# A change to a kernel

A Trainium2 kernel in raw Bass. Each change is traced through the code before it is run; then its result is given, and at the end why.

## The inputs

From the reference program:

~~~python
kernel_name = 'mk_conv_seq_d1_conv_nchw256_r4_8aa79f'
~~~

The reference program's inputs, by name, type and shape:

~~~text
x: float32 [16, 64, 16, 16]
L0_conv_norm1_g: float32 [64]
L0_conv_norm1_b: float32 [64]
L0_conv_in_w: float32 [192, 64]
L0_conv_in_b: float32 [192]
L0_conv_out_w: float32 [64, 64]
L0_conv_out_b: float32 [64]
L0_conv_proj_w: float32 [64, 64]
L0_conv_proj_b: float32 [64]
L0_conv_norm2_g: float32 [64]
L0_conv_norm2_b: float32 [64]
L0_conv_fc1_w: float32 [256, 64]
L0_conv_fc1_b: float32 [256]
L0_conv_fc2_w: float32 [64, 256]
L0_conv_fc2_b: float32 [64]
~~~

## The kernel

This version passes the check below. Parts that the changes do not touch are left out, as marked.

~~~python
from contextlib import ExitStack
import numpy as np
import concourse.bass as bass
from concourse import mybir
F32 = mybir.dt.float32
BF16 = mybir.dt.bfloat16
ALU = mybir.AluOpType
ACT = mybir.ActivationFunctionType
AX = mybir.AxisListType
B, C, HH, WW = 16, 64, 16, 16
WIN, SHIFT = 8, 4
HEADS = 8
D = C // HEADS
HIDDEN = 4 * C
EPS = 1e-6
P = 128
TOK = HH * WW
TILES = B // 2
L = WIN * WIN
BLK = TOK // P
GRP = BLK * 2
SLOTS = 4
RG = SLOTS * D
M2 = HIDDEN // P
STEP = 2 * TOK
STEPS = TILES // 2
ALL = TILES * TOK
QB = 4
VB = 5
AHEAD = 3
NV = 10
B1, BQK, QS, BV, OUTB, PROJB, B2, FC2B, FC1B = 0, 1, 2, 3, 4, 5, 6, 7, 8
E_VEC = 0
E_SEL = E_VEC + NV
E_SPREAD = E_SEL + 4
E_ONES = E_SPREAD + 8
E_SLOT = E_ONES + 2
E_ROW = E_SLOT + SLOTS
E_G1 = E_ROW + 2
E_IN = E_G1 + 2
EARLY = E_IN + 3 * C
LATE = HIDDEN + M2 * C + 2 * P + C
def swin_block_kernel(nc, x_tok_d, x_ch_d, early_d, ident_d, late_d, out_d):
    ctx = ExitStack()
    with ctx:
        def sb(name, shape, dtype=F32):
            return ctx.enter_context(nc.sbuf_tensor(name, shape, dtype))
        def bank(name, n=1):
            return ctx.enter_context(nc.psum_tensor(name, [P, n, 512], F32))
        def sem(name):
            return ctx.enter_context(nc.semaphore(name))
# ... lines 52 to 54 left out
        ident_sb = sb("ident_sb", [P, P])
        ident = ident_sb[:]
        late = sb("late", [P, LATE])
        vec = early[:, E_VEC:E_VEC + NV]
        sel4 = early[:, E_SEL:E_SEL + 4]
        spread8 = early[:, E_SPREAD:E_SPREAD + 8]
        ones2 = early[:, E_ONES:E_ONES + 2]
        slot_mask = early[:, E_SLOT:E_SLOT + SLOTS]
        row_mask = early[:, E_ROW:E_ROW + 2]
        g1 = early[:, E_G1:E_G1 + 1]
        g2 = early[:, E_G1 + 1:E_G1 + 2]
        w_in_t = early[:, E_IN:EARLY]
        w_fc1_t = late[:, 0:HIDDEN]
        w_fc2_t = late[:, HIDDEN:HIDDEN + M2 * C]
        w_v_x = late[0:C, HIDDEN + M2 * C:HIDDEN + M2 * C + P]
        out_w_x = late[0:C, HIDDEN + M2 * C + P:HIDDEN + M2 * C + 2 * P]
        proj_w_t = late[0:C, HIDDEN + M2 * C + 2 * P:LATE]
        mean_w = sb("mean_w", [P, P])
        w_scaled = sb("w_scaled", [P, 3 * C])
        w_qkv = sb("w_qkv", [P, 3 * C])
        b_qk = sb("b_qk", [P, 1])
        b_v = sb("b_v", [P, 1])
        w_out = sb("w_out", [P, 2, C])
        b_out = sb("b_out", [P, 1])
        w_fc1_s = sb("w_fc1_s", [P, HIDDEN])
        w_fc1 = sb("w_fc1", [P, HIDDEN])
        b_fc1 = sb("b_fc1", [P, M2])
        minus_sel = sb("minus_sel", [P, 4, L], BF16)
        zeros = sb("zeros", [P, P])
        stats1 = sb("stats1", [P, 2, GRP, 6])
        mv1 = sb("mv1", [P, 2, GRP, 2])
        var1 = sb("var1", [P, 2, GRP])
        rstd1 = sb("rstd1", [P, 2, GRP])
        minus_half = sb("minus_half", [P, GRP])
        xhat = sb("xhat", [P, 2, TOK])
        xn = sb("xn", [P, 2, TOK])
        qk = sb("qk", [P, QB, 2, TOK])
        masked = sb("masked", [P, QB, SLOTS, 2, TOK])
        vz = sb("vz", [P, VB, 2, BLK, HEADS, 4 * D])
        row_max = sb("row_max", [P, 2, 32])
        max_t = sb("max_t", [P, 2, 32])
        max_x = sb("max_x", [P, 2, 2, TOK], BF16)
        probs = sb("probs", [P, 2, 1024])
        sums = sb("sums", [P, 16, 32])
        recip = sb("recip", [P, 16, 2])
        attn_tok = sb("attn_tok", [P, 16, 16])
        attn = sb("attn", [P, TOK])
        y_all = sb("y_all", [P, ALL])
        y_sq = sb("y_sq", [P, TOK])
        y_part = sb("y_part", [P, TOK])
        y_mean = sb("y_mean", [P, BLK, 2])
        y_msq = sb("y_msq", [P, BLK, 2])
        y_var = sb("y_var", [P, BLK, 2])
        rstd2 = sb("rstd2", [P, BLK, 2])
        rstd2_x = sb("rstd2_x", [P, 2, BLK, P])
        z_all = sb("z_all", [P, ALL])
        hidden = sb("hidden", [P, 2, M2, 2, STEP])
        result = sb("result", [P, 2, STEP])
        ps_s = bank("ps_s", 2)
        ps_t = bank("ps_t", 2)
        ps_m = bank("ps_m", 2)
        ps_u = bank("ps_u")
        ps_o = bank("ps_o")
        early_loaded = sem("early_loaded")
        ident_loaded = sem("ident_loaded")
        late_loaded = sem("late_loaded")
        xch_loaded = sem("xch_loaded")
        zeros_set = sem("zeros_set")
        half_set = sem("half_set")
        mean_w_set = sem("mean_w_set")
        masked_zeroed = [sem(f"masked_zeroed{i}") for i in range(QB)]
        vz_zeroed = sem("vz_zeroed")
        vz_zeroed_act = sem("vz_zeroed_act")
        vz_zeroed_dve = sem("vz_zeroed_dve")
        vz_set = sem("vz_set")
        bias_product_done = sem("bias_product_done")
        b_qk_made = sem("b_qk_made")
        w_in_scaled = sem("w_in_scaled")
        w_in_mean_done = sem("w_in_mean_done")
        w_qkv_made = sem("w_qkv_made")
        minus_sel_made = sem("minus_sel_made")
        late_products_done = sem("late_products_done")
        late_weights_made = sem("late_weights_made")
        w_fc1_scaled = sem("w_fc1_scaled")
        w_fc1_mean_done = sem("w_fc1_mean_done")
        w_fc1_made = sem("w_fc1_made")
        x_stats_done = sem("x_stats_done")
        x_moments_done = sem("x_moments_done")
        x_var_done = sem("x_var_done")
        x_rstd_done = sem("x_rstd_done")
        x_scaled = sem("x_scaled")
        x_first_var_done = sem("x_first_var_done")
# ... lines 147 to 189 left out
        XTOK = [(0, 1), (1, 2), (2, 4), (4, 8)]
        def bf16_high(ap):
            return ap.bitcast(BF16).rearrange("q (i b) -> q i b", b=2)[:, :, 1]
        def xtok_load(k):
            return next(i for i, (a, b) in enumerate(XTOK) if a <= k < b)
        def tile_ok(k):
            return 0 <= k < TILES
        def tokens(k):
            return slice(k * TOK, (k + 1) * TOK)
        def score_bank(k, w):
            return ps_t if k == 0 and w == 1 else ps_s
        def scores_t_bank(k, w):
            return ps_m if k >= TILES - 3 and w == 1 else ps_t
        SPLIT = (TILES - 5, TILES - 4)
        def store_parts(s):
            return [(0, STEP // 2), (STEP // 2, STEP)] if s == STEPS - 1 else [(0, STEP)]
        def spread_bank(k):
            if k < TILES - 4:
                return ps_m[:, 1, :]
            return (ps_u[:, 0, 0:], ps_u[:, 0, TOK:], ps_o[:, 0, 0:], ps_o[:, 0, TOK:])[k - TILES + 4]
        def fc1_bank(s, m):
            return (ps_s, ps_t, ps_m)[(2 * s + m) % 3]
        def fc2_bank(s, a=0):
            return ps_o if s == 2 else ps_m if a else ps_u
        block = ctx.enter_context(nc.Block())
        @block.sync
        def _(sp):
            def mask_heads(k, dst, src, done, heads=SLOTS):
                b = k % QB
                sp.wait_ge(qk_copied, k + 1)
                if k < QB:
                    sp.wait_ge(masked_zeroed[k], 1)
                else:
                    sp.wait_ge(scores_shifted, 2 * (k - QB) + 2)
                for h in range(heads):
                    sp.dma_start(masked[dst + h:dst + C:SLOTS, b, h], qk[src + h:src + C:SLOTS, b]).then_inc(done, 16)
            for i, (a, b) in enumerate(XTOK[:2]):
                sp.dma_start(x_tok[:, a * TOK:b * TOK], x_tok_d[:, a * TOK:b * TOK]).then_inc(xtok_loaded[i], 16)
            mask_heads(0, C, 0, q_masked[0], 2)
            for k in range(1, TILES):
                mask_heads(k, 0, C, k_masked[k % QB], 2 if k in (1, 2) else SLOTS)
                mask_heads(k, C, 0, q_masked[k % QB])
            for s in range(STEPS):
# ... lines 233 to 235 left out
            for s in range(STEPS):
                sp.wait_ge(stored[s], 16 * len(store_parts(s)))
        @block.tensor
        def _(pe):
            def warm_up(products, ps=ps_t):
                for _ in range(products):
                    nc.tensor.matmul(ps[:, 0, 0:P], zeros[:], zeros[:], start=True, stop=True)
            def x_transpose(k):
                if k == 0:
                    pe.wait_ge(x_first_scaled, 1)
                    pe.wait_ge(ident_loaded, 16)
                else:
                    pe.wait_ge(x_scaled, k)
                if k >= 1:
                    pe.wait_ge(v_copied, 2 * k)
                for n in range(BLK):
                    ins = nc.tensor.transpose(ps_m[:, 0, n * P:(n + 1) * P],
                                              xhat[:, k % 2, n * P:(n + 1) * P], ident)
                ins.then_inc(x_transposed, 1)
            def project_qk(k):
                pe.wait_ge(xn_copied, k + 1)
                if k >= 2 * AHEAD + 1:
                    pe.wait_ge(z_done, k - 2 * AHEAD)
                for w in range(2):
                    r = slice(C * w, C * w + C)
                    for s in range(2):
                        ins = nc.tensor.matmul(ps_m[C * s:C * s + C, w, 0:TOK], w_qkv[r, C * s:C * s + C],
                                               xn[r, k % 2, :], start=True, stop=True, tile_position=(C * w, C * s))
                ins.then_inc(qk_projected, 1)
            def project_v(k):
                if k == 0:
                    pe.wait_ge(qk_copied, 1)
                for n in range(BLK):
                    for w in range(2):
                        r = slice(C * w, C * w + C)
                        for u in range(2):
                            t = slice((2 * n + u) * L, (2 * n + u + 1) * L)
                            ins = nc.tensor.matmul(ps_m[C * u:C * u + C, w, TOK + n * C:TOK + (n + 1) * C],
                                                   xn[r, k % 2, t], w_qkv[r, 2 * C:3 * C],
                                                   start=True, stop=True, tile_position=(C * w, C * u))
                ins.then_inc(v_projected, 1)
            def project_qkv(k):
                project_qk(k)
                project_v(k)
            def score_unit(ps, base, stationary, k, w, n, g, u):
                b = k % QB
                r = base + RG * g
                t = slice((2 * n + u) * L, (2 * n + u + 1) * L)
                o = L * (u if base else u ^ g)
                return nc.tensor.matmul(ps[o:o + L, g, n * TOK:(n + 1) * TOK], qk[r:r + RG, b, w, t],
                                        masked[r:r + RG, b, :, w, t], start=(n == 0), stop=True,
                                        skip_group_check=True, tile_position=(r, o))
            def scores_ready(k, w):
                if k == 0:
# ... lines 290 to 297 left out
            def scores_t_ready(k, w):
# ... lines 299 to 304 left out
                if k + w >= 1 and scores_t_bank(k, w) is ps_t:
                    pe.wait_ge(probs_done, 2 * k + w - (k > TILES - 3))
                if scores_t_bank(k, w) is ps_m:
                    pe.wait_ge(z_done, k - 3)
                    if k == TILES - 3:
# ... lines 310 to 312 left out
            def scores(k, w):
                scores_ready(k, w)
                for n in range(BLK):
                    for g in range(2):
                        for u in range(2):
                            ins = score_unit(score_bank(k, w), 0, qk, k, w, n, g, u)
                ins.then_inc(scores_done, 1)
            def scores_both(k, w, j, v):
                scores_ready(k, w)
                scores_t_ready(j, v)
                for n in range(BLK):
                    for g in range(2):
                        for u in range(2):
                            ins = score_unit(ps_s, 0, qk, k, w, n, g, u)
                    if n == BLK - 1:
                        ins.then_inc(scores_done, 1)
                    for g in range(2):
                        for u in range(2):
                            score_unit(scores_t_bank(j, v), C, qk, j, v, n, g, u)
            def scores_t(j, w):
                scores_t_ready(j, w)
                for n in range(BLK):
                    for g in range(2):
                        for u in range(2):
                            score_unit(scores_t_bank(j, w), C, qk, j, w, n, g, u)
            def shift_scores(k, w):
# ... lines 339 to 341 left out
                for e in range(2):
                    for g in range(2):
                        for u in range(2):
                            r = L * (u ^ g)
                            t4 = scores_t_bank(k, w)[L * u:L * u + L, g, :].rearrange("q (c e i) -> q c e i", c=8, e=2)
                            ins = nc.tensor.matmul(t4[:, :, e, :], minus_sel[r:r + L, 2 * e + g, :],
                                                   max_x[r:r + L, k % 2, w, :].rearrange("q (c i) -> q c i", c=8),
                                                   start=False, stop=True, skip_group_check=True, tile_position=(r, L * u))
                ins.then_inc(scores_shifted, 1)
            def weigh_values(k, w):
                pe.wait_ge(probs_done, 2 * k + w + 1)
                if w == 0:
                    pe.wait_ge(v_copied, 2 * k + 2)
                    if k >= 1:
                        pe.wait_ge(sums_transposed, k)
                    if k in (0, VB - 1):
                        pe.wait_ge(vz_set, 4 if k else 2)
                u5 = ps_u[:, 0, :].rearrange("q (w n e g i) -> q w n e g i", w=2, n=BLK, e=2, g=2)
                for g in range(2):
                    for n in range(BLK):
                        for h in range(SLOTS):
                            c = ((g * BLK + n) * SLOTS + h) * L
                            ins = nc.tensor.matmul(u5[32 * h:32 * h + 32, w, n, :, g, :],
                                                   vz[:, k % VB, w, n, SLOTS * g + h, :], probs[:, w, c:c + L],
                                                   start=True, stop=True, tile_position=(0, 32 * h))
                ins.then_inc(values_weighed, 1)
            def project_out(k):
                pe.wait_ge(attn_done, k + 1)
                if k == 0:
                    pe.wait_ge(late_weights_made, 6)
                    pe.wait_ge(w_fc1_made, 1)
                if k >= 1:
                    pe.wait_ge(y_var_done, k)
                for u in range(2):
                    ins = nc.tensor.matmul(ps_o[C * u:C * u + C, 0, 0:TOK], w_out[:, u, :], attn[:],
                                           start=True, stop=True, tile_position=(0, C * u))
                ins.then_inc(out_projected, 1)
            def y_sum(k):
                pe.wait_ge(y_done, k + 1)
                pe.wait_ge(y_squared, k + 1)
                for w in range(BLK):
                    for s in range(2):
                        for j in range(2):
                            c = w * P + C * j
                            src = y_sq[:, c:c + C] if s else y_all[:, k * TOK + c:k * TOK + c + C]
                            ins = nc.tensor.matmul(ps_o[C * j:C * j + C, 0, 4 * w + 2 * s:4 * w + 2 * s + 2], src, ones2,
                                                   start=True, stop=True, tile_position=(0, C * j))
                ins.then_inc(y_summed, 1)
            def y_spread(k):
# ... lines 391 to 399 left out
                elif k == TILES - 2:
                    pe.wait_ge(y_var_done, TILES)
                for n in range(BLK):
                    ins = nc.tensor.transpose(spread_bank(k)[:, n * P:(n + 1) * P], rstd2_x[:, k % 2, n, :], ident)
                ins.then_inc(y_rstd_spread, 1)
            def fc1(s, m):
# ... lines 406 to 413 left out
                for w in range(2):
                    r = slice(C * w, C * w + C)
                    ins = nc.tensor.matmul(fc1_bank(s, m)[:, w, :], w_fc1[r, m * P:(m + 1) * P],
                                           z_all[r, s * STEP:(s + 1) * STEP],
# ... lines 418 to 434 left out
            def late_products_out():
                pe.wait_ge(late_loaded, 16)
                pe.wait_ge(b_qk_made, 1)
                nc.tensor.matmul(ps_o[:, 0, 0:C], out_w_x, proj_w_t, start=True, stop=True)
                for w in range(2):
                    nc.tensor.matmul(ps_o[C * w:C * w + C, 0, C:C + 1], proj_w_t, vec[0:C, OUTB:OUTB + 1],
                                     start=True, stop=True)
            def late_products_bias():
                for m in range(M2):
                    nc.tensor.matmul(ps_o[:, 0, C + 1 + m:C + 2 + m], w_fc1_t[0:C, m * P:(m + 1) * P],
                                     vec[0:C, B2:B2 + 1], start=True, stop=True)
                nc.tensor.matmul(ps_o[:, 0, C + 3:C + 4], w_v_x, vec[0:C, B1:B1 + 1],
                                 start=True, stop=True).then_inc(late_products_done, 1)
            def fc1_mean():
                pe.wait_ge(w_fc1_scaled, 1)
                pe.wait_ge(late_weights_made, 5)
                nc.tensor.matmul(ps_o[:, 0, TOK:2 * TOK], mean_w[:], w_fc1_s[:],
                                 start=True, stop=True).then_inc(w_fc1_mean_done, 1)
            def bias_of_v():
                pe.wait_ge(late_weights_made, 5)
                for w in range(2):
                    ins = nc.tensor.matmul(ps_o[C * w:C * w + C, 0, C + 4:C + 5], w_out[:, 0, :], b_v[:],
                                           start=True, stop=True)
                ins.then_inc(late_products_done, 1)
# ... lines 459 to 470 left out
            def slot(t):
                more = tile_ok(t + 1)
                if more:
                    scores_both(t + 1, 0, t, 0)
                else:
                    scores_t(t, 0)
                if t == 1:
                    x_transpose(AHEAD + 1)
                if t >= TILES - 2:
                    y_spread(t - AHEAD - 1)
                shift_scores(t, 0)
                if t == 1:
                    weigh_values(0, 1)
                if tile_ok(t + AHEAD):
                    project_qkv(t + AHEAD)
                if t >= 2:
                    weigh_values(t - 1, 1)
                    project_out(t - 2)
                if more:
                    scores_both(t + 1, 1, t, 1)
                else:
                    scores_t(t, 1)
                shift_scores(t, 1)
                if t == 1:
                    fc1_mean()
                    bias_of_v()
                if tile_ok(t + AHEAD + 1):
                    x_transpose(t + AHEAD + 1)
                if AHEAD <= t < TILES - 3:
                    y_spread(t - AHEAD)
                weigh_values(t, 0)
                if t >= 2:
                    y_sum(t - 2)
            pe.wait_ge(zeros_set, 1)
            warm_up(8)
            pe.wait_ge(early_loaded, 16)
            nc.tensor.matmul(ps_o[:, 0, 0:1], w_in_t[0:C, 0:2 * C], vec[0:C, B1:B1 + 1],
                             start=True, stop=True).then_inc(bias_product_done, 1)
            warm_up(3)
            pe.wait_ge(mean_w_set, 1)
            pe.wait_ge(w_in_scaled, 1)
            nc.tensor.matmul(ps_u[:, 0, 0:3 * C], mean_w[:], w_scaled[:],
                             start=True, stop=True).then_inc(w_in_mean_done, 1)
            warm_up(1)
            x_transpose(0)
            warm_up(2)
            pe.wait_ge(w_qkv_made, 1)
            project_qk(0)
            late_products_out()
            warm_up(2)
            project_v(0)
            scores(0, 0)
            x_transpose(1)
            scores(0, 1)
            project_qkv(1)
            warm_up(2, ps_u)
            first_slot()
            for t in range(1, TILES):
                slot(t)
# ... lines 530 to 551 left out
        def _(dve):
            def groups(ap):
                return ap.rearrange("q (n c) -> q n c", n=GRP)
            def ln1_stats(k):
                b = k % 2
                dve.wait_ge(xtok_loaded[xtok_load(k)], 16)
                if k >= 3:
                    dve.wait_ge(x_var_done, k - 2)
                for n in range(GRP):
                    c = k * TOK + n * C
                    nc.vector.bn_stats(stats1[:, b, n, :], x_tok[:, c:c + C]).then_inc(x_stats_done, 1)
                dve.wait_ge(x_stats_done, GRP * k + GRP)
                for n in range(GRP):
                    ins = nc.vector.bn_aggr(mv1[:, b, n, :], stats1[:, b, n, :])
                ins.then_inc(x_moments_done, 1)
            def ln1_var_first():
                dve.wait_ge(x_moments_done, 1)
                nc.vector.tensor_scalar(var1[:, 0, :], mv1[:, 0, :, 1], EPS, None, op0=ALU.add).then_inc(x_first_var_done, 1)
            def ln1_scale_first():
                dve.wait_ge(x_rstd_done, 1)
                nc.vector.tensor_tensor(groups(xhat[:, 0, :]), groups(x_tok[:, tokens(0)]),
                                        rstd1[:, 0, :].unsqueeze(2).to_broadcast([P, GRP, C]),
                                        op=ALU.mult).then_inc(x_first_scaled, 1)
            def find_max(k, w):
                dve.wait_ge(scores_done, 2 * k + w + 1)
                if k >= 1:
                    dve.wait_ge(max_transposed, 2 * k + w - 1)
                nc.vector.tensor_reduce(row_max[:, w, 0:16],
                                        score_bank(k, w)[:].rearrange("q g (h j) -> q (g h) j", j=L),
                                        axis=AX.X, op=ALU.max).then_inc(max_found, 1)
            def split_max(k, w):
                dve.wait_ge(max_found, 2 * k + w + 1)
                nc.vector.tensor_tensor(row_max[:, w, 16:32], row_max[:, w, 0:16], bf16_high(row_max[:, w, 0:16]),
                                        op=ALU.subtract).then_inc(max_split, 1)
            def transpose_max(k, w):
                dve.wait_ge(max_split, 2 * k + w + 1)
                if k >= 1:
                    dve.wait_ge(max_spread, 2 * k + w - 1)
                nc.vector.transpose(max_t[:, w, :], row_max[:, w, :]).then_inc(max_transposed, 1)
            def transpose_sums(k):
                dve.wait_ge(values_weighed, 2 * k + 2)
                if k >= 1:
                    dve.wait_ge(attn_scaled, k)
                nc.vector.transpose(sums[:].rearrange("q n r -> q (n r)"), ps_u[:, 0, :]).then_inc(sums_transposed, 1)
            def invert_sums(k):
                dve.wait_ge(sums_transposed, k + 1)
                nc.vector.reciprocal(recip[:], sums[:, :, 2 * D:2 * D + 2]).then_inc(recip_done, 1)
            def scale_attn(k):
                dve.wait_ge(recip_done, k + 1)
                if k >= 1:
                    dve.wait_ge(attn_done, k)
                nc.vector.tensor_tensor(attn_tok[:].rearrange("q n (u d) -> q n u d", u=2),
                                        sums[:, :, 0:2 * D].rearrange("q n (u d) -> q n u d", u=2),
                                        recip[:].unsqueeze(3).to_broadcast([P, 16, 2, D]),
                                        op=ALU.mult).then_inc(attn_scaled, 1)
            def transpose_attn(k):
                dve.wait_ge(attn_scaled, k + 1)
                if k >= 1:
                    dve.wait_ge(out_projected, k)
                nc.vector.transpose(attn[:], attn_tok[:].rearrange("q n e -> q (n e)")).then_inc(attn_done, 1)
            def residual(k):
                dve.wait_ge(out_projected, k + 1)
                if k == 0:
                    dve.wait_ge(xch_loaded, 16)
                    dve.wait_ge(late_weights_made, 6)
                nc.vector.scalar_tensor_tensor(y_all[:, tokens(k)], ps_o[:, 0, 0:TOK], b_out[:, 0:1], x_ch[:, tokens(k)],
                                               op0=ALU.add, op1=ALU.add).then_inc(y_done, 1)
            def ln2_var(k):
                o = ps_o[:, 0, 0:8].rearrange("q (n s w) -> q n s w", n=BLK, s=2)
                dve.wait_ge(y_summed, k + 1)
                if k >= TILES - 2:
# ... lines 623 to 629 left out
                nc.vector.scalar_tensor_tensor(y_var[:], o[:, :, 1, :], EPS, y_msq[:],
                                               op0=ALU.add, op1=ALU.subtract).then_inc(y_var_done, 1)
            def ln2_scale(k):
                dve.wait_ge(y_rstd_spread, k + 2 if k in (TILES - 4, TILES - 2) else k + 1)
                nc.vector.tensor_tensor(z_all[:, tokens(k)], y_all[:, tokens(k)], spread_bank(k)[:, 0:TOK],
                                        op=ALU.mult).then_inc(z_done, 1)
            def mask_k_first(w):
                if w == 0:
                    dve.wait_ge(qk_first_copied, 1)
                else:
                    dve.wait_ge(qk_copied, 1)
                for h in range(3):
                    ins = nc.vector.tensor_scalar(masked[0:C, 0, h, w], qk[C:P, 0, w], slot_mask[C:P, h:h + 1], None,
                                                  op0=ALU.mult)
                ins.then_inc(k_masked_dve, 1)
            def late_weights():
                dve.wait_ge(late_products_done, 1)
                for u in range(2):
                    nc.vector.tensor_scalar(w_out[:, u, :], ps_o[:, 0, 0:C], row_mask[:, u:u + 1], None,
                                            op0=ALU.mult).then_inc(late_weights_made, 1)
                nc.vector.tensor_tensor(b_fc1[:], ps_o[:, 0, C + 1:C + 1 + M2], vec[:, FC1B:FC1B + M2],
                                        op=ALU.add).then_inc(late_weights_made, 1)
                nc.vector.tensor_tensor(b_out[:], ps_o[:, 0, C:C + 1], vec[:, PROJB:PROJB + 1],
                                        op=ALU.add).then_inc(late_weights_made, 1)
                nc.vector.tensor_tensor(b_v[:], ps_o[:, 0, C + 3:C + 4], vec[:, BV:BV + 1],
                                        op=ALU.add).then_inc(late_weights_made, 1)
            def late_bias():
                dve.wait_ge(late_weights_made, 5)
                dve.wait_ge(late_products_done, 2)
                nc.vector.tensor_tensor(b_out[:], b_out[:], ps_o[:, 0, C + 4:C + 5], op=ALU.add).then_inc(late_weights_made, 1)
                dve.wait_ge(w_fc1_mean_done, 1)
                dve.wait_ge(w_fc1_scaled, 1)
                nc.vector.tensor_tensor(w_fc1[:], w_fc1_s[:], ps_o[:, 0, TOK:2 * TOK],
                                        op=ALU.subtract).then_inc(w_fc1_made, 1)
            def set_ones(first, last):
                v = vz[:, first:last].rearrange("q b w n h e -> q (b w n h) e")
                for u in range(2):
                    nc.vector.memset(v[L * u:L * u + L, :, 2 * D + u:2 * D + u + 1], 1.0).then_inc(vz_set, 1)
            def spread_max_dve(k, w):
                dve.wait_ge(max_transposed, 2 * k + w + 1)
                if k >= 2:
                    dve.wait_ge(scores_shifted, 2 * (k - 2) + w + 1)
                nc.vector.tensor_tensor(max_x[:, k % 2, w, :].rearrange("q (c i) -> q c i", c=8),
                                        bf16_high(max_t[:, w, :]).unsqueeze(1).to_broadcast([P, 8, 32]),
                                        spread8.unsqueeze(2).to_broadcast([P, 8, 32]),
                                        op=ALU.mult).then_inc(max_spread, 1)
            def mask_k_half(k):
                dve.wait_ge(qk_copied, k + 1)
                dve.wait_ge(masked_zeroed[k], 1)
                for h in (2, 3):
                    ins = nc.vector.tensor_scalar(masked[0:C, k, h], qk[C:P, k], slot_mask[C:P, h:h + 1], None,
                                                  op0=ALU.mult)
                ins.then_inc(k_masked_dve, 1)
            def finish(s):
                dve.wait_ge(y_done, 2 * s + 2)
                if s >= 2:
                    dve.wait_ge(stored[s - 2], 16)
                for i, (a, b) in enumerate(store_parts(s)):
                    dve.wait_ge(fc2_done, s + 1 + i)
                    nc.vector.scalar_tensor_tensor(result[:, s % 2, a:b], fc2_bank(s, a)[:, 0, a:b], vec[:, FC2B:FC2B + 1],
                                                   y_all[:, s * STEP + a:s * STEP + b],
                                                   op0=ALU.add, op1=ALU.add).then_inc(result_done, 1)
            def slot(t):
                if tile_ok(t - AHEAD):
                    ln2_var(t - AHEAD)
                if AHEAD < t < TILES - 2:
                    ln2_scale(t - AHEAD - 1)
                if tile_ok(t + 1):
                    find_max(t + 1, 0)
                if t >= TILES - 2:
                    ln2_scale(t - AHEAD - 1)
                if t == 0:
                    mask_k_half(2)
                if t >= 1 and tile_ok(t + AHEAD + 2):
                    ln1_stats(t + AHEAD + 2)
                if tile_ok(t - 1):
                    transpose_sums(t - 1)
                if tile_ok(t + 1):
                    split_max(t + 1, 0)
                if tile_ok(t - 2) and t - 2 not in SPLIT:
                    residual(t - 2)
                if tile_ok(t + 1):
                    transpose_max(t + 1, 0)
                if tile_ok(t - 1):
                    invert_sums(t - 1)
                if tile_ok(t + 1):
                    find_max(t + 1, 1)
                if tile_ok(t - 1):
                    scale_attn(t - 1)
                if tile_ok(t + 1):
                    split_max(t + 1, 1)
                if t == 0:
                    late_weights()
                if tile_ok(t + 1):
                    transpose_max(t + 1, 1)
                if t == 0:
                    dve.wait_ge(vz_zeroed, 2)
                    set_ones(VB - 1, VB)
                if tile_ok(t - 1):
                    transpose_attn(t - 1)
                if t == 1:
                    late_bias()
            nc.vector.memset(zeros[:], 0.0).then_inc(zeros_set, 1)
            nc.vector.memset(mean_w[:], 1.0 / P).then_inc(mean_w_set, 1)
            nc.vector.memset(masked[:, 0].rearrange("q h w t -> q (h w t)"), 0.0).then_inc(masked_zeroed[0], 1)
            nc.vector.memset(vz[:, 1].rearrange("q w n h e -> q (w n h e)"), 0.0).then_inc(vz_zeroed_dve, 1)
            ln1_stats(0)
            ln1_var_first()
            dve.wait_ge(early_loaded, 16)
            nc.vector.tensor_scalar(w_scaled[:, 0:C], w_in_t[:, 0:C], g1, float(D) ** -0.5,
                                    op0=ALU.mult, op1=ALU.mult)
            nc.vector.tensor_scalar(w_scaled[:, C:3 * C], w_in_t[:, C:3 * C], g1, None,
                                    op0=ALU.mult).then_inc(w_in_scaled, 1)
            ln1_stats(1)
            ln1_scale_first()
            dve.wait_ge(w_in_mean_done, 1)
            dve.wait_ge(w_in_scaled, 1)
            nc.vector.tensor_tensor(w_qkv[:], w_scaled[:], ps_u[:, 0, 0:3 * C], op=ALU.subtract).then_inc(w_qkv_made, 1)
            dve.wait_ge(bias_product_done, 1)
            nc.vector.tensor_scalar(b_qk[:], ps_o[:, 0, 0:1], vec[:, BQK:BQK + 1], vec[:, QS:QS + 1],
                                    op0=ALU.add, op1=ALU.mult).then_inc(b_qk_made, 1)
            ln1_stats(2)
            ln1_stats(3)
            mask_k_first(0)
            mask_k_first(1)
            find_max(0, 0)
            find_max(0, 1)
            split_max(0, 0)
            transpose_max(0, 0)
            spread_max_dve(0, 0)
# ... lines 760 to 763 left out
            ln1_stats(4)
            dve.wait_ge(vz_zeroed, 1)
            dve.wait_ge(vz_zeroed_dve, 1)
            dve.wait_ge(vz_zeroed_act, 2)
            set_ones(0, VB - 1)
            ln1_stats(5)
            for t in range(TILES):
# ... lines 771 to 789 left out
        def _(act):
            def copy_xn(k):
                act.wait_ge(x_transposed, k + 1)
                if k >= 2:
                    act.wait_ge(v_projected, k - 1)
                nc.scalar.activation(xn[:, k % 2, :], ps_m[:, 0, 0:TOK], ACT.Copy).then_inc(xn_copied, 1)
            def copy_qk(k):
                act.wait_ge(v_projected, k + 1)
                if k >= QB:
                    act.wait_ge(scores_shifted, 2 * (k - QB) + 2)
                nc.scalar.activation(qk[:, k % QB], ps_m[:, :, 0:TOK], ACT.Identity,
                                     bias=b_qk[:, 0:1]).then_inc(qk_copied, 1)
            def copy_qk_first():
                act.wait_ge(qk_projected, 1)
                act.wait_ge(b_qk_made, 1)
                for w in range(2):
                    nc.scalar.activation(qk[:, 0, w], ps_m[:, w, 0:TOK], ACT.Identity,
                                         bias=b_qk[:, 0:1]).then_inc(qk_copied if w else qk_first_copied, 1)
            def copy_v(k):
                act.wait_ge(v_projected, k + 1)
                if k in (0, VB - 1):
                    act.wait_ge(vz_zeroed, 2 if k else 1)
                elif k == 1:
                    act.wait_ge(vz_zeroed_dve, 1)
                elif k < VB:
                    act.wait_ge(vz_zeroed_act, k - 1)
                if k >= VB:
                    act.wait_ge(values_weighed, 2 * (k - VB) + 2)
                for u in range(2):
                    r = slice(L * u, L * u + L)
                    nc.scalar.activation(
                        vz[r, k % VB, :, :, :, D * u:D * u + D].rearrange("q w n h d -> q w (n h) d"),
                        ps_m[r, :, TOK:TOK + P].rearrange("q w (m d) -> q w m d", d=D),
                        ACT.Copy).then_inc(v_copied, 1)
            def exponentiate(k, w):
                act.wait_ge(scores_shifted, 2 * k + w + 1)
                if k >= 1:
                    act.wait_ge(values_weighed, 2 * (k - 1) + w + 1)
                nc.scalar.activation(probs[:, w, :], scores_t_bank(k, w)[:].rearrange("q g c -> q (g c)"), ACT.Exp).then_inc(probs_done, 1)
            def bias_y(k):
                act.wait_ge(out_projected, k + 1)
                if k > SPLIT[0]:
                    act.wait_ge(y_done, k)
                nc.scalar.activation(y_part[:], ps_o[:, 0, 0:TOK], ACT.Identity, bias=b_out[:, 0:1]).then_inc(y_part_done, 1)
            def square_y(k):
                act.wait_ge(y_done, k + 1)
                if k >= 1:
                    act.wait_ge(y_summed, k)
                nc.scalar.activation(y_sq[:], y_all[:, tokens(k)], ACT.Square).then_inc(y_squared, 1)
            def mask_k_first():
                act.wait_ge(qk_copied, 1)
                act.wait_ge(masked_zeroed[0], 1)
                for w in range(2):
                    nc.scalar.activation(masked[0:C, 0, 3, w], qk[C:P, 0, w], ACT.Copy,
                                         scale=slot_mask[C:P, 3:4]).then_inc(k_masked_act, 1)
            def mask_q_first(w):
                for h in (2, 3):
                    ins = nc.scalar.activation(masked[C:P, 0, h, w], qk[0:C, 0, w], ACT.Copy, scale=slot_mask[0:C, h:h + 1])
                ins.then_inc(q_masked_act, 1)
            def square_mean(k):
                act.wait_ge(y_summed, k + 1)
                if k >= 1:
                    act.wait_ge(y_var_done, k)
                nc.scalar.activation(y_msq[:], ps_o[:, 0, 0:8].rearrange("q (n s w) -> q n s w", n=BLK, s=2)[:, :, 0, :],
                                     ACT.Square).then_inc(y_msq_done, 1)
            def gelu(s, m):
                act.wait_ge(fc1_done, 2 * s + m + 1)
                if s == 0 and m == 0:
                    act.wait_ge(late_weights_made, 3)
                if s >= 2:
                    act.wait_ge(fc2_done, s - 1)
                nc.scalar.activation(hidden[:, s % 2, m], fc1_bank(s, m)[:], ACT.Gelu,
                                     bias=b_fc1[:, m:m + 1]).then_inc(gelu_done, 1)
            def slot(t):
                exponentiate(t, 0)
                if tile_ok(t + AHEAD):
                    copy_qk(t + AHEAD)
                    copy_v(t + AHEAD)
                if t - 2 in SPLIT:
                    bias_y(t - 2)
                if tile_ok(t - 2):
                    square_y(t - 2)
                exponentiate(t, 1)
                if tile_ok(t + AHEAD + 1):
                    copy_xn(t + AHEAD + 1)
                if tile_ok(t - 2):
                    square_mean(t - 2)
            act.dma_start(early[:], early_d).then_inc(early_loaded, 16)
            act.dma_start(ident_sb[:], ident_d).then_inc(ident_loaded, 16)
            for i, (a, b) in enumerate(XTOK[2:], 2):
                act.dma_start(x_tok[:, a * TOK:b * TOK], x_tok_d[:, a * TOK:b * TOK]).then_inc(xtok_loaded[i], 16)
                if i == 2:
                    act.dma_start(late[:], late_d).then_inc(late_loaded, 16)
            act.dma_start(x_ch[:], x_ch_d).then_inc(xch_loaded, 16)
            act.wait_ge(early_loaded, 16)
            nc.scalar.activation(minus_sel[:], sel4.unsqueeze(2).to_broadcast([P, 4, L]), ACT.Copy).then_inc(minus_sel_made, 1)
            act.wait_ge(zeros_set, 1)
            for b in (2, 3):
                nc.scalar.activation(vz[:, b].rearrange("q w n h e -> q (w n h e)"), zeros[:, 0:1].to_broadcast([P, 1024]),
                                     ACT.Copy).then_inc(vz_zeroed_act, 1)
            copy_xn(0)
            copy_qk_first()
            mask_k_first()
            copy_v(0)
            mask_q_first(0)
            copy_xn(1)
            mask_q_first(1)
            copy_qk(1)
            copy_v(1)
            act.wait_ge(late_loaded, 16)
            nc.scalar.activation(w_fc1_s[:], w_fc1_t, ACT.Copy, scale=g2).then_inc(w_fc1_scaled, 1)
            copy_xn(2)
            exponentiate(0, 0)
            copy_qk(2)
# ... lines 904 to 917 left out
            for s in range(2, STEPS):
                for m in range(M2):
                    gelu(s, m)
        @block.gpsimd
        def _(pool):
            def groups(ap):
                return ap.rearrange("q (n c) -> q n c", n=GRP)
            def ln1_rstd(k):
                b = k % 2
                if k == 0:
                    pool.wait_ge(x_first_var_done, 1)
                else:
                    pool.wait_ge(x_moments_done, k + 1)
                    nc.gpsimd.tensor_scalar(var1[:, b, :], mv1[:, b, :, 1], 1.0, EPS,
                                            op0=ALU.mult, op1=ALU.add).then_inc(x_var_done, 1)
                    pool.wait_ge(x_var_done, k)
                nc.gpsimd.tensor_tensor(rstd1[:, b, :], var1[:, b, :], minus_half[:], op=ALU.pow).then_inc(x_rstd_done, 1)
            def ln1_scale(k):
                b = k % 2
                pool.wait_ge(x_rstd_done, k + 1)
                if k >= 2:
                    pool.wait_ge(x_transposed, k - 1)
                nc.gpsimd.tensor_tensor(groups(xhat[:, b, :]), groups(x_tok[:, tokens(k)]),
                                        rstd1[:, b, :].unsqueeze(2).to_broadcast([P, GRP, C]),
                                        op=ALU.mult).then_inc(x_scaled, 1)
            def spread_max(k, w):
                pool.wait_ge(max_transposed, 2 * k + w + 1)
                if k >= 2:
                    pool.wait_ge(scores_shifted, 2 * (k - 2) + w + 1)
                nc.gpsimd.tensor_tensor(max_x[:, k % 2, w, :].rearrange("q (c i) -> q c i", c=8),
                                        bf16_high(max_t[:, w, :]).unsqueeze(1).to_broadcast([P, 8, 32]),
                                        spread8.unsqueeze(2).to_broadcast([P, 8, 32]),
                                        op=ALU.mult).then_inc(max_spread, 1)
            def ln2_rstd(k):
                pool.wait_ge(y_var_done, k + 1)
                if k >= 1:
                    pool.wait_ge(y_rstd_wide, k)
                nc.gpsimd.tensor_tensor(rstd2[:].rearrange("q n w -> q (n w)"), y_var[:].rearrange("q n w -> q (n w)"),
                                        minus_half[:], op=ALU.pow).then_inc(y_rstd_done, 1)
            def ln2_widen(k):
                pool.wait_ge(y_rstd_done, k + 1)
                if k >= 2:
                    pool.wait_ge(y_rstd_spread, k - 1)
                nc.gpsimd.tensor_scalar(rstd2_x[:, k % 2].rearrange("q w (u c) -> q w u c", u=2),
                                        rstd2[:].unsqueeze(3).to_broadcast([P, BLK, 2, C]), 1.0, None,
                                        op0=ALU.mult).then_inc(y_rstd_wide, 1)
            def residual(k):
                pool.wait_ge(y_part_done, k - SPLIT[0] + 1)
                nc.gpsimd.tensor_tensor(y_all[:, tokens(k)], y_part[:], x_ch[:, tokens(k)], op=ALU.add).then_inc(y_done, 1)
            def zero_values(b):
                nc.gpsimd.memset(vz[:, b].rearrange("q w n h e -> q (w n h e)"), 0.0).then_inc(vz_zeroed, 1)
            def slot(t):
                if t >= 1:
                    spread_max(t, 1)
                if tile_ok(t - AHEAD):
                    ln2_rstd(t - AHEAD)
                    ln2_widen(t - AHEAD)
                if tile_ok(t + 1):
                    spread_max(t + 1, 0)
                if tile_ok(t + AHEAD + 2):
                    ln1_rstd(t + AHEAD + 2)
                    ln1_scale(t + AHEAD + 2)
                if t - 2 in SPLIT:
                    residual(t - 2)
            def zero_masked(b):
                nc.gpsimd.memset(masked[:, b].rearrange("q h w t -> q (h w t)"), 0.0).then_inc(masked_zeroed[b], 1)
            nc.gpsimd.memset(minus_half[:], -0.5).then_inc(half_set, 1)
            zero_masked(1)
            zero_masked(2)
            zero_values(0)
            pool.wait_ge(half_set, 1)
            ln1_rstd(0)
            ln1_rstd(1)
            ln1_scale(1)
            pool.wait_ge(early_loaded, 16)
            ln1_rstd(2)
            ln1_scale(2)
            pool.wait_ge(max_found, 1)
            zero_masked(3)
            ln1_rstd(3)
            ln1_scale(3)
            zero_values(VB - 1)
            ln1_rstd(4)
            ln1_scale(4)
# ... lines 1002 to 1006 left out
def kernel(**inputs):
# ... lines 1008 to 1014 left out
    q = np.arange(P)
    ident = np.eye(P, dtype=f)
    row_ch = (q // D // 2 % 2 * SLOTS + q // 32) * D + q % D
    qk_ch = (q % C // 32 * SLOTS + q % SLOTS) * D + q % 32 // SLOTS
    slot_mask = np.zeros((P, SLOTS), f)
    slot_mask[q, q % SLOTS] = 1
    in_w = np.concatenate([a["in_w"][qk_ch[:C]], a["in_w"][C + qk_ch[:C]], a["in_w"][2 * C:]], 0)
    sel4 = np.zeros((P, 4), f)
    sel4[q, q // 32 % 2 * 2 + q % 16 // 8] = -1
    spread8 = np.zeros((P, 8), f)
    spread8[q, q % 8] = 1
    ones2 = np.zeros((P, 2), f)
    ones2[q, q // C] = 1.0 / C
    row_mask = np.zeros((P, 2), f)
    row_mask[q, q // D % 2] = 1
    def twice(v):
        return np.concatenate([v, v], 0)
# ... lines 1032 to 1044 left out
    for name, v in (("x_tok_d", x_tok), ("x_ch_d", x_ch), ("early_d", early), ("ident_d", ident), ("late_d", late)):
        arrays[name] = np.ascontiguousarray(v)
        args.append(nc.dram_tensor(name, v.shape, mybir.dt.from_np(v.dtype), kind="ExternalInput").ap())
    args.append(nc.dram_tensor("out_d", (P, ALL), F32, kind="ExternalOutput").ap())
# ... lines 1049 to 1054 left out
~~~

## The check

Each version is built for the chip and then run in the instruction-level simulator with its race detector on. The run must end, and the outputs must be finite and agree with the reference within bounds. A version can fail by a data race, a semaphore race, a deadlock, NaN or inf, wrong values, a read of memory that it has not written, or a refusal by the build. The simulator fills memory that was never written with NaN and refuses most reads of bytes that still belong to an earlier tile.

## Change 1, to the kernel above

~~~diff
--- before.py
+++ after.py
@@ -71,7 +71,9 @@
         proj_w_t = late[0:C, HIDDEN + M2 * C + 2 * P:LATE]
         mean_w = sb("mean_w", [P, P])
         w_scaled = sb("w_scaled", [P, 3 * C])
-        w_qkv = sb("w_qkv", [P, 3 * C])
+        w_qk = sb("w_qk", [P, 2 * C])
+        centre = sb("centre", [P, P])
+        w_v = sb("w_v", [P, P])
         b_qk = sb("b_qk", [P, 1])
         b_v = sb("b_v", [P, 1])
         w_out = sb("w_out", [P, 2, C])
@@ -90,7 +92,7 @@
         xn = sb("xn", [P, 2, TOK])
         qk = sb("qk", [P, QB, 2, TOK])
         masked = sb("masked", [P, QB, SLOTS, 2, TOK])
-        vz = sb("vz", [P, VB, 2, BLK, HEADS, 4 * D])
+        vz = sb("vz", [P, VB, BLK, 2, HEADS, 4 * D])
         row_max = sb("row_max", [P, 2, 32])
         max_t = sb("max_t", [P, 2, 32])
         max_x = sb("max_x", [P, 2, 2, TOK], BF16)
@@ -131,7 +133,11 @@
         b_qk_made = sem("b_qk_made")
         w_in_scaled = sem("w_in_scaled")
         w_in_mean_done = sem("w_in_mean_done")
-        w_qkv_made = sem("w_qkv_made")
+        w_qk_made = sem("w_qk_made")
+        centre_made = sem("centre_made")
+        w_v_zeroed = sem("w_v_zeroed")
+        w_v_centred = sem("w_v_centred")
+        w_v_made = sem("w_v_made")
         minus_sel_made = sem("minus_sel_made")
         late_products_done = sem("late_products_done")
         late_weights_made = sem("late_weights_made")
@@ -259,20 +265,18 @@
                 for w in range(2):
                     r = slice(C * w, C * w + C)
                     for s in range(2):
-                        ins = nc.tensor.matmul(ps_m[C * s:C * s + C, w, 0:TOK], w_qkv[r, C * s:C * s + C],
+                        ins = nc.tensor.matmul(ps_m[C * s:C * s + C, w, 0:TOK], w_qk[r, C * s:C * s + C],
                                                xn[r, k % 2, :], start=True, stop=True, tile_position=(C * w, C * s))
                 ins.then_inc(qk_projected, 1)
             def project_v(k):
                 if k == 0:
                     pe.wait_ge(qk_copied, 1)
+                    pe.wait_ge(w_v_made, 2)
                 for n in range(BLK):
-                    for w in range(2):
-                        r = slice(C * w, C * w + C)
-                        for u in range(2):
-                            t = slice((2 * n + u) * L, (2 * n + u + 1) * L)
-                            ins = nc.tensor.matmul(ps_m[C * u:C * u + C, w, TOK + n * C:TOK + (n + 1) * C],
-                                                   xn[r, k % 2, t], w_qkv[r, 2 * C:3 * C],
-                                                   start=True, stop=True, tile_position=(C * w, C * u))
+                    for u in range(2):
+                        t = slice((2 * n + u) * L, (2 * n + u + 1) * L)
+                        ins = nc.tensor.matmul(ps_m[C * u:C * u + C, n, TOK:TOK + P], xn[:, k % 2, t], w_v[:],
+                                               start=True, stop=True, tile_position=(0, C * u))
                 ins.then_inc(v_projected, 1)
             def project_qkv(k):
                 project_qk(k)
@@ -362,7 +366,7 @@
                         for h in range(SLOTS):
                             c = ((g * BLK + n) * SLOTS + h) * L
                             ins = nc.tensor.matmul(u5[32 * h:32 * h + 32, w, n, :, g, :],
-                                                   vz[:, k % VB, w, n, SLOTS * g + h, :], probs[:, w, c:c + L],
+                                                   vz[:, k % VB, n, w, SLOTS * g + h, :], probs[:, w, c:c + L],
                                                    start=True, stop=True, tile_position=(0, 32 * h))
                 ins.then_inc(values_weighed, 1)
             def project_out(k):
@@ -509,12 +513,15 @@
             warm_up(3)
             pe.wait_ge(mean_w_set, 1)
             pe.wait_ge(w_in_scaled, 1)
-            nc.tensor.matmul(ps_u[:, 0, 0:3 * C], mean_w[:], w_scaled[:],
+            nc.tensor.matmul(ps_u[:, 0, 0:2 * C], mean_w[:], w_scaled[:, 0:2 * C],
                              start=True, stop=True).then_inc(w_in_mean_done, 1)
+            pe.wait_ge(centre_made, 1)
+            nc.tensor.matmul(ps_s[:, 0, 0:C], centre[:], w_scaled[:, 2 * C:3 * C],
+                             start=True, stop=True).then_inc(w_v_centred, 1)
             warm_up(1)
             x_transpose(0)
             warm_up(2)
-            pe.wait_ge(w_qkv_made, 1)
+            pe.wait_ge(w_qk_made, 1)
             project_qk(0)
             late_products_out()
             warm_up(2)
@@ -662,7 +669,7 @@
                 nc.vector.tensor_tensor(w_fc1[:], w_fc1_s[:], ps_o[:, 0, TOK:2 * TOK],
                                         op=ALU.subtract).then_inc(w_fc1_made, 1)
             def set_ones(first, last):
-                v = vz[:, first:last].rearrange("q b w n h e -> q (b w n h) e")
+                v = vz[:, first:last].rearrange("q b n w h e -> q (b n w h) e")
                 for u in range(2):
                     nc.vector.memset(v[L * u:L * u + L, :, 2 * D + u:2 * D + u + 1], 1.0).then_inc(vz_set, 1)
             def spread_max_dve(k, w):
@@ -732,7 +739,7 @@
             nc.vector.memset(zeros[:], 0.0).then_inc(zeros_set, 1)
             nc.vector.memset(mean_w[:], 1.0 / P).then_inc(mean_w_set, 1)
             nc.vector.memset(masked[:, 0].rearrange("q h w t -> q (h w t)"), 0.0).then_inc(masked_zeroed[0], 1)
-            nc.vector.memset(vz[:, 1].rearrange("q w n h e -> q (w n h e)"), 0.0).then_inc(vz_zeroed_dve, 1)
+            nc.vector.memset(vz[:, 1].rearrange("q n w h e -> q (n w h e)"), 0.0).then_inc(vz_zeroed_dve, 1)
             ln1_stats(0)
             ln1_var_first()
             dve.wait_ge(early_loaded, 16)
@@ -740,11 +747,13 @@
                                     op0=ALU.mult, op1=ALU.mult)
             nc.vector.tensor_scalar(w_scaled[:, C:3 * C], w_in_t[:, C:3 * C], g1, None,
                                     op0=ALU.mult).then_inc(w_in_scaled, 1)
+            dve.wait_ge(ident_loaded, 16)
+            nc.vector.tensor_scalar(centre[:], ident, 1.0 / P, None, op0=ALU.subtract).then_inc(centre_made, 1)
             ln1_stats(1)
             ln1_scale_first()
             dve.wait_ge(w_in_mean_done, 1)
             dve.wait_ge(w_in_scaled, 1)
-            nc.vector.tensor_tensor(w_qkv[:], w_scaled[:], ps_u[:, 0, 0:3 * C], op=ALU.subtract).then_inc(w_qkv_made, 1)
+            nc.vector.tensor_tensor(w_qk[:], w_scaled[:, 0:2 * C], ps_u[:, 0, 0:2 * C], op=ALU.subtract).then_inc(w_qk_made, 1)
             dve.wait_ge(bias_product_done, 1)
             nc.vector.tensor_scalar(b_qk[:], ps_o[:, 0, 0:1], vec[:, BQK:BQK + 1], vec[:, QS:QS + 1],
                                     op0=ALU.add, op1=ALU.mult).then_inc(b_qk_made, 1)
@@ -799,6 +808,12 @@
                     act.wait_ge(scores_shifted, 2 * (k - QB) + 2)
                 nc.scalar.activation(qk[:, k % QB], ps_m[:, :, 0:TOK], ACT.Identity,
                                      bias=b_qk[:, 0:1]).then_inc(qk_copied, 1)
+            def make_w_v():
+                act.wait_ge(w_v_centred, 1)
+                act.wait_ge(w_v_zeroed, 1)
+                for w in range(2):
+                    r = slice(C * w, C * w + C)
+                    nc.scalar.activation(w_v[r, r], ps_s[r, 0, 0:C], ACT.Copy).then_inc(w_v_made, 1)
             def copy_qk_first():
                 act.wait_ge(qk_projected, 1)
                 act.wait_ge(b_qk_made, 1)
@@ -818,8 +833,8 @@
                 for u in range(2):
                     r = slice(L * u, L * u + L)
                     nc.scalar.activation(
-                        vz[r, k % VB, :, :, :, D * u:D * u + D].rearrange("q w n h d -> q w (n h) d"),
-                        ps_m[r, :, TOK:TOK + P].rearrange("q w (m d) -> q w m d", d=D),
+                        vz[r, k % VB, :, :, :, D * u:D * u + D].rearrange("q n w h d -> q n (w h) d"),
+                        ps_m[r, :, TOK:TOK + P].rearrange("q n (m d) -> q n m d", d=D),
                         ACT.Copy).then_inc(v_copied, 1)
             def exponentiate(k, w):
                 act.wait_ge(scores_shifted, 2 * k + w + 1)
@@ -885,9 +900,10 @@
             nc.scalar.activation(minus_sel[:], sel4.unsqueeze(2).to_broadcast([P, 4, L]), ACT.Copy).then_inc(minus_sel_made, 1)
             act.wait_ge(zeros_set, 1)
             for b in (2, 3):
-                nc.scalar.activation(vz[:, b].rearrange("q w n h e -> q (w n h e)"), zeros[:, 0:1].to_broadcast([P, 1024]),
+                nc.scalar.activation(vz[:, b].rearrange("q n w h e -> q (n w h e)"), zeros[:, 0:1].to_broadcast([P, 1024]),
                                      ACT.Copy).then_inc(vz_zeroed_act, 1)
             copy_xn(0)
+            make_w_v()
             copy_qk_first()
             mask_k_first()
             copy_v(0)
@@ -965,7 +981,7 @@
                 pool.wait_ge(y_part_done, k - SPLIT[0] + 1)
                 nc.gpsimd.tensor_tensor(y_all[:, tokens(k)], y_part[:], x_ch[:, tokens(k)], op=ALU.add).then_inc(y_done, 1)
             def zero_values(b):
-                nc.gpsimd.memset(vz[:, b].rearrange("q w n h e -> q (w n h e)"), 0.0).then_inc(vz_zeroed, 1)
+                nc.gpsimd.memset(vz[:, b].rearrange("q n w h e -> q (n w h e)"), 0.0).then_inc(vz_zeroed, 1)
             def slot(t):
                 if t >= 1:
                     spread_max(t, 1)
@@ -985,6 +1001,7 @@
             zero_masked(1)
             zero_masked(2)
             zero_values(0)
+            nc.gpsimd.memset(w_v[:], 0.0).then_inc(w_v_zeroed, 1)
             pool.wait_ge(half_set, 1)
             ln1_rstd(0)
             ln1_rstd(1)
~~~

### Trace

1. Hunks in order.
- Allocations: `w_qkv` [P,192] goes; `w_qk` [P,128], `centre` [P,128] and `w_v` [P,128] come.
- `vz` axes become [P, VB, BLK, 2, HEADS, 32].
- Semaphores: `w_qkv_made` becomes `w_qk_made`; `centre_made`, `w_v_zeroed`, `w_v_centred`, `w_v_made` are added.
- PE `project_qk` reads `w_qk`; `project_v` becomes four K=128 products into `ps_m[64u.., n, 256:384]`, with a wait for `w_v_made` 2 at k=0.
- `weigh_values` indexes `vz[..., n, w, ...]`.
- PE prologue: the mean product narrows to 128 columns; a new product goes into `ps_s[:, 0, 0:64]`.
- DVE: `set_ones` and a memset are renamed; `centre` is made; `w_qk` replaces `w_qkv`.
- ACT: `make_w_v` after `copy_xn(0)`; `copy_v` patterns; the memset-like copy is renamed.
- Pool: `zero_values` is renamed; a memset of `w_v` is added.

2. Space. Growth is 3*512 - 768 = 768 bytes per partition. The printed tensors sum to about 145 KiB if `x_tok` and `x_ch` are 8 KiB each, far below the roughly 208 KiB usable. PSUM allocation is unchanged at 2+2+2+1+1 = 8 banks.

3. Does `centre` hold the right matrix? `tensor_scalar(centre[:], ident, 1.0 / P, None, op0=ALU.subtract)` gives I - 1/128, which is symmetric, so lhsT.T is itself. The product with `w_scaled[:, 128:192]` is w minus the mean over 128 rows. The old path subtracted `mean_w` (1/128 everywhere) times the same columns, the same quantity. Its input is guarded by `dve.wait_ge(ident_loaded, 16)`, and the ACT queue issues that DMA without a prior wait. An SBUF source and an immediate are legal for DVE.

4. Is the centring product ordered after its operands? PE has passed `w_in_scaled` 1 for `w_scaled`, whose v columns are written by the incrementing instruction, and waits `centre_made` 1. Nothing writes either tensor afterwards. `start=True` on the first write of `ps_s` bank 0 overwrites, so no stale value enters.

5. `w_qk`: DVE writes all 128 columns from `w_scaled[:, 0:2 * C]` and `ps_u[:, 0, 0:2 * C]`, exactly the columns the narrowed product fills. `project_qk` reads `C*s:C*s+C` for s=0,1, columns 0..127. The next PE write to `ps_u`, `warm_up(2, ps_u)`, comes after PE has passed `w_qk_made`, so the DVE read is over.

6. `w_v` writers. Pool memsets it whole and increments `w_v_zeroed`. ACT waits for `w_v_centred` 1 and `w_v_zeroed` 1, then writes `w_v[r, r]` from `ps_s[r, 0, 0:C]`: w=0 gives rows 0..63, cols 0..63; w=1 gives rows 64..127, cols 64..127. Partitions match in and out. Off-diagonal blocks stay 0. PE waits for `w_v_made` 2, the sum of both increments, so both blocks have landed; the memset is ordered transitively. Every byte is written.

7. `ps_s` bank 0 reuse. Could scores overwrite the centred weights before ACT reads them? The PE order is the centring product, warm-up into `ps_t`, `x_transpose(0)` into `ps_m`, `project_qk(0)` into `ps_m`, `late_products_out` into `ps_o`, then `project_v(0)` with `pe.wait_ge(w_v_made, 2)`, and only then `scores(0, 0)`. Closed by that wait. No other engine touches `ps_s` during the ACT read, so no bank collision arises either. DVE's first read is `find_max(0, 0)`, after scores.

8. Deadlock in the prologue. Pool reaches the new memset after three unguarded memsets and `minus_half`. DVE reaches `centre` after early and ident loads; `ln1_stats(0)` needs only the first load. PE needs `centre_made` before `x_transpose(0)`; does DVE need that transpose earlier? No: before `centre`, DVE waits only on loads and its own counts. `x_first_scaled` comes from DVE's next instructions, which need `x_rstd_done` from Pool, and Pool's `ln1_rstd(0)` needs `x_first_var_done`, issued before `centre`. ACT: `copy_xn(0)` needs the transpose, `make_w_v` needs what PE issued earlier, and `copy_qk_first` needs `project_qk(0)`, which needs only `xn_copied` and `w_qk_made`. PE then waits for `qk_copied` 1 and `w_v_made` 2, both reachable. No cycle.

9. New `project_v` arithmetic. For n=0,u=0, t = 0:64; stationary `xn[:, k%2, 0:64]` is [128,64], moving `w_v` [128,128], output [64,128]. Output column 64w+c sums `xn[64w+i, t] * wv[i, c]`, since the other block is zero and `xn` is fully written and finite. For n=1,u=1, t = 192:256, output partitions 64..127, bank 1. `tile_position=(0, 64)` agrees with operand start partition 0 and output start 64. 128 fp32 columns at 256..383 stay in one bank.

10. PSUM bits and row tiles. Each v product is a lone start/stop group; clearing bits leaves the q/k data at columns 0:256, which nothing accumulates onto. Could the v product collide with `project_qk` in one bank? `project_qk` w=1 uses row tile 64 on bank 1. The Trainium skill's tensor engine page says matmuls complete in program order; the colliding case its PSUM page gives is different row tiles running together, and a product spanning all 128 rows shares row groups with each of them. It cannot run beside them. The four v products share one row span, so the collision does not arise among them.

11. Engines around `ps_m`. At k=0, `project_v` waits for `qk_copied` 1, incremented by the w=1 copy, which follows the w=0 copy on ACT; both banks are free. At k=1, 4 and 7 `copy_qk` waits for `v_projected` k+1, so ACT reads after all writes. The bank-1 spread read by DVE is closed by `z_done` in `project_qk` from k=7; before that, k - AHEAD spread work has not begun (the first spread is in slot 3, after `project_qkv(6)`). `x_transpose(k)` waits for `v_copied` 2k. `xn` reuse in `copy_xn(k)` waits for `v_projected` k-1. The increments still number one per k.

12. `copy_v` shapes. Output `vz[r, b, :, :, :, 8u:8u+8]` merges w (step 256) with h (step 32, count 8), a legal merge: [64,2,16,8]. Input `ps_m[r, :, 256:384]` is [64, n=2, 16, 8], m = 8w+h. Element (n, 8w+h, d) is channel 8h+d of window half w, block n, matching the new vz order. Both have a partition dim and three free dims.

13. `vz` readers. `vz[:, k % VB, n, w, SLOTS*g+h, :]` is a [128,32] slice and still pairs with `probs[:, w, c:c+L]` and `u5[..., w, n, :, g, :]`. `set_ones` flattens contiguous axes and sets element 16+u in every slot, layout-independent. All memsets cover 1024 contiguous elements. Copies at k=5..7 wait for `values_weighed`, unchanged, on the same slot bytes.

14. Omitted lines: the missing parts of first_slot, fc1, scores_ready and others are not printed; no printed line still uses `w_qkv` or `w_qkv_made`.

15. Weighing. No fault was found. The riskiest access is the use of `ps_s` bank 0 for the centred weights, closed by `pe.wait_ge(w_v_made, 2)` before `scores(0, 0)`; the layout swap of `vz` agrees in writer and reader. The forecast is a pass.

Verdict before the run: it passes the check (chance of passing: 92 in 100).

### Result

The version passed the check.

## Why change 1 passed

A near version failed with a data race:

~~~text
PsumBankConflict: PSUM bank conflict (core 0): DVE READ(ps_u) and the earlier PE WRITE(ps_u) both use PSUM bank 6, partitions 0-31, and nothing orders them: the earlier instruction is PE instruction #14 and engine DVE is only synchronized with PE instructions through #13.
Prior Instruction I-172 :  PE Matmult wait:S[centre_made]>=1 out=[dt.float32@ps_u_set+128:[[512, 128], [1, 64]]] in=[dt.float32@w_scaled_set+128:[[192, 128], [1, 64]], dt.float32@centre_set:[[128, 128], [1, 128]]] start_tensor_calc=True stop_tensor_calc=True tile_size=(128, 128) tile_position=(0, 0)  update:S[w_v_centred]++1
[cut]
~~~

From that version to this one:

~~~diff
--- before.py
+++ after.py
@@ -517,5 +517,5 @@
                              start=True, stop=True).then_inc(w_in_mean_done, 1)
             pe.wait_ge(centre_made, 1)
-            nc.tensor.matmul(ps_u[:, 0, 2 * C:3 * C], centre[:], w_scaled[:, 2 * C:3 * C],
+            nc.tensor.matmul(ps_s[:, 0, 0:C], centre[:], w_scaled[:, 2 * C:3 * C],
                              start=True, stop=True).then_inc(w_v_centred, 1)
             warm_up(1)
@@ -814,5 +814,5 @@
                 for w in range(2):
                     r = slice(C * w, C * w + C)
-                    nc.scalar.activation(w_v[r, r], ps_u[r, 0, 2 * C:3 * C], ACT.Copy).then_inc(w_v_made, 1)
+                    nc.scalar.activation(w_v[r, r], ps_s[r, 0, 0:C], ACT.Copy).then_inc(w_v_made, 1)
             def copy_qk_first():
                 act.wait_ge(qk_projected, 1)
~~~

The easiest place to break was the bank chosen for the centred v weights. After the mean product into `ps_u[:, 0, 0:2 * C]`, DVE waits for `w_in_mean_done`, the only count of PE in that wait (`w_in_scaled` is its own), and then reads those columns to make `w_qk`. PE meanwhile waits for `centre_made` and issues the centring product.

The near version sent that product to `ps_u[:, 0, 2 * C:3 * C]`: other columns, same bank. PE instruction #14 is that product. The instructions before it number 8 + 1 + 3 + 1 = 13 and #13 is the mean product, so `w_in_mean_done` covers it and not #14. The message names the DVE read of `ps_u` in bank 6 on partitions 0-31. It is the `w_qk` subtraction: the other printed DVE reads of `ps_u`, in `transpose_sums`, `ln2_scale` and `finish`, wait for `values_weighed`, `y_rstd_spread` and `fc2_done`, which PE raises long after #14. The rule, from the message and the Trainium skill's PSUM page, is that two engines must be ordered per bank and quadrant, even on disjoint columns.

Here the product goes to `ps_s[:, 0, 0:C]`, which DVE first reads in `find_max(0, 0)`. ACT reads it in `make_w_v`. PE's next write to `ps_s` is in `scores(0, 0)`, after `pe.wait_ge(w_v_made, 2)` in `project_v(0)`. PE's next write to `ps_u`, `warm_up(2, ps_u)`, comes after `w_qk_made`. A run on a chip: not run.

The trace in hindsight. The forecast was right. Step 7 decided it: once the centring product is written, no engine but ACT touches `ps_s` until `w_v_made` reaches 2. Step 5 supplies the other half, that the next PE write to `ps_u` comes after the `w_qk_made` wait; this is the order the near version lacked.

The 768-byte growth, the sum near 145 KiB, the `w_v_made` count of 2 and the [64,2,16,8] shapes recount correctly. Step 10's claim that a 128-row product cannot run beside a 64-row tile is an inference from the row groups, and the simulator pass does not settle it for the chip. Step 14 set the left-out lines aside; the pass settles that none of them uses a removed name in a way that fails.

To carry over. When a product is split in two and another engine waits only for the first half, check which PSUM bank the second half writes: disjoint columns of the bank being read still conflict. Then check that the new bank's next writer waits for its reader.
